# A change to a kernel

A Trainium2 kernel in raw Bass. Each change is traced through the code before it is run; then its result is given, and at the end why.

## The inputs

The reference program's inputs, by name, type and shape:

~~~text
x: float32 [2, 256, 256]
fside_BxSxS_0: float32 [2, 256, 256]
ctx_1024: float32 [2, 4096, 256]
L0_xattn_Wq: float32 [256, 256]
L0_xattn_bq: float32 [256]
L0_xattn_Wk: float32 [256, 256]
L0_xattn_bk: float32 [256]
L0_xattn_Wv: float32 [256, 256]
L0_xattn_bv: float32 [256]
L0_xattn_Wp: float32 [256, 256]
L0_xattn_bp: float32 [256]
L0_attn_q_w: float32 [256, 256]
L0_attn_q_b: float32 [256]
L0_attn_k_w: float32 [256, 256]
L0_attn_k_b: float32 [256]
L0_attn_v_w: float32 [256, 256]
L0_attn_v_b: float32 [256]
L0_attn_o_w: float32 [256, 256]
L0_attn_o_b: float32 [256]
L0_ffn_w1s: float32 [256, 1024]
L0_ffn_w2s: float32 [256, 1024]
L0_ffn_w3s: float32 [1024, 256]
L0_ffn_W1: float32 [8, 256, 1024]
L0_ffn_W2: float32 [8, 256, 1024]
L0_ffn_W3: float32 [8, 1024, 256]
L0_ffn_Wg: float32 [256, 8]
L1_xattn_w_q: float32 [256, 256]
L1_xattn_b_q: float32 [256]
L1_xattn_w_k: float32 [256, 256]
L1_xattn_b_k: float32 [256]
L1_xattn_w_v: float32 [256, 256]
L1_xattn_b_v: float32 [256]
L1_xattn_w_o: float32 [256, 256]
L1_xattn_b_o: float32 [256]
L1_attn_Wqkv: float32 [768, 256]
L1_attn_bqkv: float32 [768]
L1_attn_Wout: float32 [256, 256]
L1_attn_bout: float32 [256]
L1_attn_Wimp: float32 [1, 256]
L1_attn_bimp: float32 [1]
L1_attn_Walpha: float32 [16, 256]
L1_attn_balpha: float32 [16]
L1_attn_spike_threshold: float32 []
L1_attn_log_k: float32 [16]
L1_attn_qk_scale: float32 []
L1_ffn_W_r: float32 [256, 256]
L1_ffn_W_k: float32 [256, 256]
L1_ffn_W_v: float32 [256, 256]
L1_ffn_mu_r: float32 [256]
L1_ffn_mu_k: float32 [256]
L2_xattn_Wq: float32 [256, 256]
L2_xattn_bq: float32 [256]
L2_xattn_Aq: float32 [16, 256]
L2_xattn_Bq: float32 [256, 16]
L2_xattn_Wf: float32 [512, 256]
L2_xattn_bf: float32 [512]
L2_xattn_Af: float32 [16, 256]
L2_xattn_Bf: float32 [512, 16]
L2_xattn_Wp: float32 [256, 256]
L2_xattn_bp: float32 [256]
L2_xattn_Ap: float32 [16, 256]
L2_xattn_Bp: float32 [256, 16]
L2_attn_W_in: float32 [256, 1024]
L2_attn_conv_w: float32 [512, 1, 4]
L2_attn_conv_b: float32 [512]
L2_attn_W_x: float32 [512, 33]
L2_attn_W_dt: float32 [512, 1]
L2_attn_b_dt: float32 [512]
L2_attn_A_log: float32 [16]
L2_attn_D: float32 [512]
L2_attn_W_out: float32 [512, 256]
L2_ffn_Wg: float32 [256, 8]
L2_ffn_W1: float32 [8, 256, 1024]
L2_ffn_b1: float32 [8, 1024]
L2_ffn_W2: float32 [8, 1024, 256]
L2_ffn_b2: float32 [8, 256]
L3_xattn_q_w: float32 [256, 256]
L3_xattn_k_w: float32 [256, 256]
L3_xattn_norm_w: float32 [256]
L3_xattn_gate_w: float32 [256, 256]
L3_xattn_gate_b: float32 [256]
L3_attn_Wq: float32 [256, 512]
L3_attn_Wk: float32 [256, 512]
L3_attn_Wv: float32 [256, 512]
L3_attn_Wo: float32 [512, 256]
L3_ffn_Wq: float32 [256, 256]
L3_ffn_Wk_c: float32 [256, 64]
L3_ffn_Wv_c: float32 [256, 64]
L3_ffn_Wk: float32 [64, 256]
L3_ffn_Wv: float32 [64, 256]
L3_ffn_Wo: float32 [256, 256]
L3_ffn_W_shared_in: float32 [256, 1024]
L3_ffn_W_shared_out: float32 [512, 256]
L3_ffn_W1_shared: float32 [256, 1024]
L3_ffn_W2_experts: float32 [8, 512, 256]
L3_ffn_Wg_gate: float32 [256, 2]
L3_ffn_We_gate: float32 [256, 8]
L3_ffn_group_bias: float32 [2]
L3_ffn_expert_bias: float32 [8]
L3_ffn_norm1_w: float32 [256]
L3_ffn_norm2_w: float32 [256]
~~~

## The kernel

This version passes the check below. Parts that the changes do not touch are left out, as marked.

~~~python
from contextlib import ExitStack, contextmanager
import concourse.bass as bass
import numpy as np
from concourse import mybir
F32 = mybir.dt.float32
ACT = mybir.ActivationFunctionType
ALU = mybir.AluOpType
AX = mybir.AxisListType
P = 128
B = 2
T = 256
C = 256
H = 16
KC = C // P
NT = B * T // P
NTOK = B * T
TB = T // P
S = 4096
ST = S // P
E = 8
FF = 1024
FC = FF // P
MASKED = -1.0e30
# ... lines 24 to 32 left out
    def __init__(self, engine, done):
        self.engine, self.done, self.n = engine, done, 0
# ... lines 35 to 38 left out
class Pool:
    def __init__(self, nc, es, prefix):
        self.nc, self.es, self.prefix = nc, es, prefix
    def sb(self, name, shape, dt=F32):
        return self.es.enter_context(self.nc.sbuf_tensor(f"{self.prefix}_{name}", shape, dt))
    def ps(self, name, shape, dt=F32):
        return self.es.enter_context(self.nc.psum_tensor(f"{self.prefix}_{name}", shape, dt))
@contextmanager
def pool(nc, prefix):
    with ExitStack() as es:
        yield Pool(nc, es, prefix)
def load(nc, pairs):
    with stage(nc, "loaded_sp", "loaded_act") as (block, loaded_sp, loaded_act):
        @block.sync
        def _(sp):
            for dst, src in pairs[0::2]:
                sp.dma_start(dst, src).then_inc(loaded_sp, 16)
            sp.wait_ge(loaded_sp, 16 * len(pairs[0::2]))
        @block.scalar
        def _(act):
            for dst, src in pairs[1::2]:
                act.dma_start(dst, src).then_inc(loaded_act, 16)
            if pairs[1::2]:
                act.wait_ge(loaded_act, 16 * len(pairs[1::2]))
def normalize(nc, K, X, xn, xnT, eps, rms=False, w=None):
# ... lines 64 to 69 left out
        shift = p.sb("shift", [P, NT])
# ... lines 71 to 104 left out
            def _(act):
                act.wait_ge(var_ready, 1)
                nc.scalar.activation(sd[:], var[:], ACT.Sqrt).then_inc(sd_ready, 1)
# ... lines 108 to 114 left out
                        last = nc.tensor.transpose(psT[:, k, t * P:(t + 1) * P], xn[:, t, k * P:(k + 1) * P], K["ident"])
                last.then_inc(turned, 1)
def gemms(nc, K, jobs, ring=4):
    with pool(nc, f"gem{nc.next_id()}") as p:
        banks = p.ps("banks", [P, ring, 512])
        turn = [sum(1 for j in jobs[:n] if j[4] == jobs[n][4]) for n in range(len(jobs))]
# ... lines 121 to 123 left out
            def view(n):
                return banks[0:jobs[n][0], n % ring, 0:jobs[n][1]]
# ... lines 126 to 133 left out
                            last = nc.tensor.transpose(view(n)[:, at:at + rows.shape[0]], rows, K["ident"])
# ... lines 135 to 154 left out
def vcopy(nc, dst):
    return lambda ps, step: nc.vector.tensor_copy(dst, ps)
def scopy(nc, dst):
    return lambda ps, step: nc.scalar.copy(dst, ps)
def vadd(nc, dst, other):
    return lambda ps, step: nc.vector.tensor_tensor(dst, ps, other, ALU.add)
def vbias(nc, dst, bias):
    return lambda ps, step: nc.vector.tensor_scalar(dst, ps, bias, None, ALU.add)
def sbias(nc, dst, bias):
    return lambda ps, step: nc.scalar.activation(dst, ps, ACT.Identity, bias=bias)
def project_T(W, n_out, xT, evac, engine, cols=NTOK, kc=KC):
    return [(P, cols, [(W[:, k, m * P:(m + 1) * P], xT[:, k, 0:cols]) for k in range(kc)], evac(m), engine)
            for m in range(n_out // P)]
def project_rows(W, n_out, xT, evac, engine, bias=None, tiles=NT, kc=KC, ones=None):
    extra = [(ones, bias)] if bias is not None else []
    return [(P, n_out, [(xT[:, k, t * P:(t + 1) * P], W[:, k, 0:n_out]) for k in range(kc)] + extra, evac(t), engine)
            for t in range(tiles)]
def over_heads(x, nh):
    return x.unsqueeze(1).to_broadcast([P, nh, x.shape[1]])
def attention(nc, K, groups, nh, scale, key_tiles, mask):
    HP = P // nh
    D = HP // 2
    G = len(groups)
    PAIRS = nh // 2
    CB = key_tiles // 2
    UNITS = CB * PAIRS
    SLOTS = 3
    NP = 3
    with pool(nc, f"att{nc.next_id()}") as p:
        psS = p.ps("psS", [P, SLOTS, 2, 512])
        psO = p.ps("psO", [P, 512])
        psM = p.ps("psM", [P, 512])
        parts = p.sb("parts", [P, nh, 2 * CB])
        mpads = [p.sb(f"mpad{i}", [P, TB, P]) for i in range(2)]
        qB = p.sb("qB", [P, 2, T])
        probs = p.sb("probs", [P, NP, 2, 512])
        OT = p.sb("OT", [P, T])
        rec = p.sb("rec", [P, T])
        if mask:
            mska = p.sb("mska", [P, 2, 512])
            mskb = p.sb("mskb", [P, 2, 2, 512])
        with stage(nc, "dve_step", "scores_ready", "max_taken", "masked", "max_ready", "max_turned",
# ... lines 197 to 207 left out
                def free_slot(n):
                    if n >= SLOTS:
                        kind, g, u = order[n - SLOTS]
                        pe.wait_ge(probs_ready if kind else max_taken, g * UNITS + u + 1)
# ... lines 212 to 230 left out
                        last = nc.tensor.transpose(psM[:, t * P:(t + 1) * P], mpads[g % 2][:, t, :], K["ident"])
# ... lines 232 to 275 left out
            def _(dve):
# ... lines 277 to 287 left out
                            step(nc.vector.tensor_tensor(mska[:], src, over_heads(K["mask_q"].rearrange("p s n -> p (s n)"), 2), ALU.add))
# ... lines 289 to 302 left out
                def shift(g):
                    dve.wait_ge(max_turned, g + 1)
                    nc.vector.tensor_tensor(qB[:, g % 2, :], psM[:, 0:T], groups[g][0], ALU.add).then_inc(shifted, 1)
                def add_mask(g):
                    for u in range(UNITS):
                        n, w = place[1, g, u], g * UNITS + u
                        dve.wait_ge(scores_ready, n + 1)
                        if w >= 2:
                            dve.wait_ge(probs_ready, w - 1)
                        nc.vector.tensor_tensor(mskb[:, w % 2, :, :], psS[:, n % SLOTS, :, :],
                                                over_heads(K["mask_k"].rearrange("p s n -> p (s n)"), 2), ALU.add).then_inc(masked, 1)
                def copy_o(g):
                    dve.wait_ge(probs_used, (g + 1) * UNITS)
                    if g:
                        dve.wait_ge(out_ready, g)
                    nc.vector.tensor_copy(OT[:], psO[:, 0:T]).then_inc(o_copied, 1)
                def divide(g):
                    dve.wait_ge(sums_ready, g + 1)
                    if g:
                        dve.wait_ge(out_ready, g)
                    nc.vector.reciprocal(rec[:], psM[:, 0:T]).then_inc(sums_used, 1)
                    dve.wait_ge(sums_used, g + 1)
                    nc.vector.tensor_tensor(groups[g][3], OT[:], rec[:], ALU.mult).then_inc(out_ready, 1)
# ... lines 326 to 337 left out
            def _(act):
                for g in range(G):
                    for u in range(UNITS):
                        n, w = place[1, g, u], g * UNITS + u
                        if w >= NP:
                            act.wait_ge(probs_used, w - NP + 1)
                        if mask:
                            act.wait_ge(masked, w + 1)
                            src = mskb[:, w % 2, :, :]
                        else:
# ... lines 348 to 353 stand in the diff
        n = sum(int(np.prod(shape[1:])) for _, shape in self.specs.values())
        self.tile = p.sb("weights", [P, n])
        cut = [n * i // 4 for i in range(5)]
        load(nc, [(self.tile[:, a:b], arrays[name][:, a:b]) for a, b in zip(cut, cut[1:]) if b > a])
    def __getitem__(self, key):
        at, shape = self.specs[key]
        n = int(np.prod(shape[1:]))
        view = self.tile[0:shape[0], at:at + n]
        if len(shape) == 3:
            view = view.rearrange("p (k n) -> p k n", k=shape[1])
        return view
def add_to_residual(nc, K, X, W, attT, kc, bias):
    gemms(nc, K, project_rows(W, C, attT, lambda t: vadd(nc, X[:, t, :], X[:, t, :]), "v",
                           bias=bias, kc=kc, ones=K["ones"][0:1, :]))
def alibi_attention(nc, K, X, arrays, specs):
    with pool(nc, "l0a") as p:
        w = Weights(nc, p, "L0_attn", arrays, specs)
        xn = p.sb("xn", [P, NT, C])
        xnT = p.sb("xnT", [P, KC, NTOK])
        qT = p.sb("qT", [P, 4, NTOK])
        kT = p.sb("kT", [P, 4, NTOK])
        v = p.sb("v", [P, NT, 512])
        attT = p.sb("attT", [P, 4, NTOK])
# ... lines 377 to 385 left out
def self_attend(nc, K, qT, kT, v, attT, nh, mask, k_tokens=T):
    chunks = H // nh
    groups = []
    for b in range(B):
        for c in range(chunks):
            def values(kt, b=b, c=c):
                return v[:, b * TB + kt, c * P:(c + 1) * P]
            groups.append((qT[:, c, b * T:(b + 1) * T], kT[:, c, b * T:(b + 1) * T], values, attT[:, c, b * T:(b + 1) * T]))
    attention(nc, K, groups, nh, float(C // H) ** -0.5, TB, mask)
def turn_all(K, rows, tiles, width, evac, engine):
    return [(P, P * min(4, tiles), [("turn", rows[:, t0 + t, k * P:(k + 1) * P], t * P) for t in range(min(4, tiles))],
# ... lines 397 to 490 stand in the diff
        w = Weights(nc, p, "L2_xattn", arrays, specs)
        xn = p.sb("xn", [P, NT, C])
        xnT = p.sb("xnT", [P, KC, NTOK])
        side = p.sb("side", [P, NT, C])
        sideT = p.sb("sideT", [P, KC, NTOK])
        qT = p.sb("qT", [P, 4, NTOK])
        kT = p.sb("kT", [P, 4, NTOK])
        v = p.sb("v", [P, NT, 512])
        attT = p.sb("attT", [P, 4, NTOK])
# ... lines 500 to 509 left out
        jobs = []
        for W, Bm, lo, xT, dst, bias in ((w["q"], w["Bq"], lowq, xnT, qT, w["bq"]), (w["k"], w["Bk"], lowf, sideT, kT, w["bk"])):
# ... lines 512 to 525 left out
def complex_attention(nc, K, X, arrays, specs):
    with pool(nc, "l3a") as p:
        w = Weights(nc, p, "L3_attn", arrays, specs)
        xn = p.sb("xn", [P, NT, C])
        xnT = p.sb("xnT", [P, KC, NTOK])
        qT = p.sb("qT", [P, 8, NTOK])
        kT = p.sb("kT", [P, 8, NTOK])
        v = p.sb("v", [P, NT, 1024])
        attT = p.sb("attT", [P, 8, NTOK])
# ... lines 535 to 546 left out
        xnT = p.sb("xnT", [P, KC, NTOK])
# ... lines 548 to 587 left out
        xnT = p.sb("xnT", [P, KC, NTOK])
# ... lines 589 to 593 left out
        at = p.sb("at", [P, NT, E])
        first = p.sb("first", [P, NT])
# ... lines 596 to 701 left out
            xnT = p1.sb("xnT", [P, KC, NTOK])
# ... lines 703 to 792 left out
            R = p1.sb("R", [P, H, 512])
# ... lines 794 to 838 left out
                        step(nc.vector.tensor_tensor(A[:, h, :], A[:, h, :], K["mask_q"].rearrange("p s n -> p (s n)"), ALU.add))
# ... lines 840 to 860 left out
                    def _(act):
                        for i in range(4):
                            act.wait_ge(shifted, i + 1)
                            nc.scalar.activation(A[:, 4 * i:4 * i + 4, :], A[:, 4 * i:4 * i + 4, :], ACT.Exp).then_inc(exp_ready, 1)
# ... lines 865 to 882 left out
        xnT = p.sb("xnT", [P, KC, NTOK])
# ... lines 884 to 895 left out
        cx = p.sb("cx", [P, ST, C])
        cxT = p.sb("cxT", [P, KC, S])
# ... lines 898 to 926 left out
                    def _(act):
                        act.wait_ge(top_ready, 2)
                        nc.scalar.activation(sc[:], sc[:], ACT.Exp, bias=top[:, 0:1], scale=1.0 / 16.0, accum_out=tot[:]).then_inc(exp_ready, 1)
                        act.wait_ge(exp_ready, 1)
# ... lines 931 to 943 left out
def state_space(nc, K, X, arrays, specs):
    DI = 2 * C
    CH = DI // P
    NS = 16
# ... lines 948 to 950 left out
        xnT = p.sb("xnT", [P, KC, NTOK])
# ... lines 952 to 956 left out
        raw = p.sb("raw", [P, CH, NTOK])
# ... lines 958 to 987 left out
            def _(act):
                step = Steps(act, act_step)
                step(nc.scalar.activation(delta[:], raw[:], ACT.Abs))
                step(nc.scalar.activation(delta[:], delta[:], ACT.Exp, scale=-1.0))
                nc.scalar.activation(delta[:], delta[:], ACT.Ln, bias=K["ones"][:, 0:1]).then_inc(soft_ready, 1)
# ... lines 993 to 1017 left out
                            last = nc.tensor.matmul(ps[:, s % 2, :], K["ident"][0:n, r:r + 1].to_broadcast([n, P]), xp[:, :], start=True, stop=True)
# ... lines 1019 to 1026 left out
                            nc.tensor.matmul(psY[:, m, :], K["ident"], hc[:, i % 3, :], start=s == 0, stop=s == NS - 1).then_inc(summed, 1)
                @block.scalar
                def _(act):
                    for i in range(NS * CH):
                        if i >= 3:
                            act.wait_ge(states_ready, 2 * (i - 2))
                        nc.scalar.activation(decay[:, i % 3, :], delta[:, i % CH, :], ACT.Exp, scale=A[:, i // CH:i // CH + 1]).then_inc(decay_ready, 1)
# ... lines 1034 to 1061 left out
                        step(nc.vector.scalar_tensor_tensor(out=yT[:, m, :], in0=xs[:, m, :], scalar=w["D"][:, m:m + 1], in1=psY[:, m, :],
                                                            op0=ALU.mult, op1=ALU.add))
# ... lines 1064 to 1069 left out
        xnT = p.sb("xnT", [P, KC, NTOK])
        W1 = [p.sb(f"W1_{i}", [P, KC, FF]) for i in range(2)]
        W2 = [p.sb(f"W2_{i}", [P, FC, C]) for i in range(2)]
        score = p.sb("score", [P, E, NT])
# ... lines 1074 to 1076 left out
        scores = p.sb("scores", [P, E, NTOK])
# ... lines 1078 to 1096 left out
                    nc.vector.scalar_tensor_tensor(out=junk[:, 1, :], in0=scores[:, e, :], scalar=score[:, e, t:t + 1], in1=w["before"][:, t, :],
                                                   op0=ALU.is_equal, op1=ALU.mult, accum_out=same[:, e, t:t + 1]).then_inc(counted, 1)
# ... lines 1099 to 1104 left out
        place = p.sb("place", [P, NT, P])
# ... lines 1106 to 1108 left out
        rows = p.sb("rows", [P, C])
# ... lines 1110 to 1140 left out
                                last = nc.tensor.transpose(psP[:, t, :], place[:, t, :], K["ident"])
# ... lines 1142 to 1155 left out
                            nc.tensor.matmul(psR[:, :], K["ones"][0:1, :], b2[0:1, i * C:(i + 1) * C], start=False, stop=True).then_inc(rows_ready, 1)
# ... lines 1157 to 1214 left out
            xnT = p1.sb("xnT", [P, KC, NTOK])
            lowk = p1.sb("lowk", [64, 1, NTOK])
            lowv = p1.sb("lowv", [64, 1, NTOK])
            qT = p1.sb("qT", [P, 4, NTOK])
            kT = p1.sb("kT", [P, 4, NTOK])
            v = p1.sb("v", [P, NT, 512])
            attT = p1.sb("attT", [P, 4, NTOK])
# ... lines 1222 to 1268 left out
            def _(dve):
                nc.vector.tensor_tensor(X[:], X[:], s1[:], ALU.add).then_inc(added, 1)
                dve.wait_ge(added, 1)
def group_weights(nc, p, logit, gate):
    G, EG = 2, E // 2
    names = ("gmax", "gsum", "gp", "emax", "esum", "ep", "prob", "rank", "cmp")
    shapes = ((P, NT), (P, NT), (P, NT, G), (P, NT, G), (P, NT, G), (P, NT, E), (P, NT, E), (P, NT, E), (P, NT, E))
    gmax, gsum, gp, emax, esum, ep, prob, rank, cmp = (p.sb(n, list(s)) for n, s in zip(names, shapes))
    with stage(nc, "dve_step", "shifted", "exp_ready") as (block, dve_step, shifted, exp_ready):
        @block.scalar
        def _(act):
            act.wait_ge(shifted, 2)
            nc.scalar.activation(gp[:], gp[:], ACT.Exp).then_inc(exp_ready, 1)
            nc.scalar.activation(ep[:], ep[:], ACT.Exp).then_inc(exp_ready, 1)
        @block.vector
        def _(dve):
# ... lines 1285 to 1296 left out
            V.tensor_tensor(by_group(ep), by_group(ep), each(flat(emax), EG), ALU.subtract).then_inc(shifted, 1)
# ... lines 1298 to 1332 left out
    ("L3_ffn", rope_and_groups),
]
def build(nc, x, out, arrays, specs, layers=None):
    with pool(nc, "top") as p:
        X = p.sb("X", [P, NT, C])
# ... lines 1338 to 1343 stand in the diff
                layer(nc, K, X, arrays, specs)
        with stage(nc, "stored") as (block, stored):
            @block.sync
            def _(sp):
                for t in range(NT):
                    sp.dma_start(out[t // TB, (t % TB) * P:(t % TB + 1) * P, :], X[:, t, :]).then_inc(stored, 16)
                sp.wait_ge(stored, 16 * NT)
def chunks(w):
    k, n = w.shape
    if k <= P:
        return w.reshape(k, 1, n)
    return w.reshape(k // P, P, n).transpose(1, 0, 2)
def pad_heads(w, d=16, fill=0.0):
    lead = w.shape[:-1]
    out = np.zeros(lead + (w.shape[-1] // d, 2 * d), np.float32)
    out[..., :d] = w.reshape(lead + (-1, d))
    out[..., d] = fill
    return out.reshape(lead + (-1,))
def column(v):
    return v.reshape(-1, P).T
def row(v):
    return v.reshape(1, -1)
# ... lines 1366 to 1377 left out
def constants():
    i = np.arange(P)
    q, k = np.arange(T)[:, None], np.arange(T)[None, :]
    mask_q = np.where(k <= q, 0.0, MASKED).astype(np.float32)
    return {
        "ident": np.eye(P, dtype=np.float32),
# ... lines 1384 to 1389 stand in the diff
def alibi_tables():
    slopes = np.array([2.0 ** (-8.0 / H) * (2.0 ** (-8.0 / H)) ** i for i in range(H)], np.float32)
    pos = np.tile(np.arange(T, dtype=np.float32), B)
    q = np.zeros((H, 32, NTOK), np.float32)
    k = np.zeros((H, 32, NTOK), np.float32)
# ... lines 1395 to 1399 left out
def layouts(i):
# ... lines 1401 to 1403 left out
    return {
        "consts": constants(),
        "L0_attn": {
            "q": chunks(pad_heads(i["L0_attn_q_w"].T)), "k": chunks(pad_heads(i["L0_attn_k_w"].T)),
            "v": chunks(pad_heads(i["L0_attn_v_w"].T)), "o": chunks(pad_heads(i["L0_attn_o_w"]).T),
            "bq": column(pad_heads(i["L0_attn_q_b"])), "bk": column(pad_heads(i["L0_attn_k_b"], fill=1.0)),
            "bv": row(pad_heads(i["L0_attn_v_b"], fill=1.0)), "bo": row(i["L0_attn_o_b"]),
# ... lines 1411 to 1426 stand in the diff
        },
        "L1_attn": {
            "qk": chunks(i["L1_attn_Wqkv"][:2 * C].T), "v": chunks(i["L1_attn_Wqkv"][2 * C:].T), "o": chunks(i["L1_attn_Wout"].T),
            "gates": chunks(np.concatenate([i["L1_attn_Walpha"], i["L1_attn_Wimp"]]).T),
# ... lines 1431 to 1484 left out
    at, spec = 0, {}
# ... lines 1486 to 1492 left out
    arrays, specs = {}, {}
    for name, blocks in layouts(inputs).items():
        if layers is not None and name not in layers and name != "consts":
            continue
        arrays[name], specs[name] = pack(blocks)
# ... lines 1498 to 1514 left out
    arrays, specs = lay_out({k: _np.asarray(v) for k, v in inputs.items()})
# ... lines 1516 to 1520 left out
~~~

## The check

Each version is built for the chip and then run in the instruction-level simulator with its race detector on. The run must end, and the outputs must be finite and agree with the reference within bounds. A version can fail by a data race, a semaphore race, a deadlock, NaN or inf, wrong values, a read of memory that it has not written, or a refusal by the build. The simulator fills memory that was never written with NaN and refuses most reads of bytes that still belong to an earlier tile. The race detector takes semaphore waits and drains, with what follows from them, as order. Queue order serves between TensorE's matmuls and transposes, except in the row-tile case below; on another engine it does not order a compute instruction's write after an earlier compute instruction's read, whatever the distance. It also counts as data races, when nothing orders them, two engines on one PSUM bank and 32-partition quadrant, reads included; two matmuls from different row tiles of one tiling mode into one bank and quadrant; and two Pool instructions in which different Q7 cores both read or both write the same 16 partitions, the cores being counted from each operand's start partition. A wait on an engine's compute instruction covers its earlier compute instructions. Most reads of SBUF or PSUM bytes last written under another tensor's name are refused, padding included.

## Change 1, to the kernel above

~~~diff
--- before.py
+++ after.py
@@ -348,6 +348,331 @@
                             act.wait_ge(scores_ready, n + 1)
                             src = psS[:, n % SLOTS, :, :]
                         nc.scalar.activation(probs[:, w % NP, :, :], src, ACT.Exp, scale=scale).then_inc(probs_ready, 1)
+BF16 = mybir.dt.bfloat16
+Q_PARTS = (0, 0, 0, 1, 1, 2)
+K_PARTS = (0, 1, 2, 0, 1, 0)
+D = C // H
+STACK = 6 * D
+SHIFT = STACK
+PLAIN_ROWS = STACK + 3
+def store_parts(nc, K, jobs):
+    with pool(nc, f"prt{nc.next_id()}") as p:
+        RING = 4
+        banks = p.ps("banks", [P, RING, 512])
+        left = p.sb("left", [P, RING, 512])
+        parts = p.sb("parts", [P, RING, 3, 512], BF16)
+        with stage(nc, "product_ready", "first_ready", "rest_ready", "second_ready", "third_ready", "stored") as \
+                (block, product_ready, first_ready, rest_ready, second_ready, third_ready, stored):
+            @block.tensor
+            def _(pe):
+                for n, (m, w, terms, _, _) in enumerate(jobs):
+                    if n >= RING:
+                        pe.wait_ge(rest_ready, n - RING + 1)
+                    for i, term in enumerate(terms):
+                        if term[0] == "turn":
+                            _, rows, at = term
+                            last = nc.tensor.transpose(banks[0:m, n % RING, at:at + rows.shape[0]], rows, K["ident"])
+                        else:
+                            last = nc.tensor.matmul(banks[0:m, n % RING, 0:w], *term, start=i == 0, stop=i == len(terms) - 1)
+                    last.then_inc(product_ready, 1)
+            @block.scalar
+            def _(act):
+                for n, (m, w, _, bias, _) in enumerate(jobs):
+                    act.wait_ge(product_ready, n + 1)
+                    if n >= RING:
+                        act.wait_ge(stored, 16 * (n - RING + 1))
+                    dst, src = parts[0:m, n % RING, 0, 0:w], banks[0:m, n % RING, 0:w]
+                    if bias is None:
+                        nc.scalar.copy(dst, src).then_inc(first_ready, 1)
+                    else:
+                        nc.scalar.activation(dst, src, ACT.Identity, bias=bias).then_inc(first_ready, 1)
+            @block.vector
+            def _(dve):
+                def third(n):
+                    m, w = jobs[n][0:2]
+                    dve.wait_ge(second_ready, n + 1)
+                    nc.vector.tensor_tensor(parts[0:m, n % RING, 2, 0:w], left[0:m, n % RING, 0:w], parts[0:m, n % RING, 1, 0:w],
+                                            ALU.subtract).then_inc(third_ready, 1)
+                for n, (m, w, _, bias, _) in enumerate(jobs):
+                    dve.wait_ge(first_ready, n + 1)
+                    if n >= RING:
+                        dve.wait_ge(third_ready, n - RING + 1)
+                    dst, src, first = left[0:m, n % RING, 0:w], banks[0:m, n % RING, 0:w], parts[0:m, n % RING, 0, 0:w]
+                    if bias is None:
+                        nc.vector.tensor_tensor(dst, src, first, ALU.subtract).then_inc(rest_ready, 1)
+                    else:
+                        nc.vector.scalar_tensor_tensor(out=dst, in0=src, scalar=bias, in1=first, op0=ALU.add, op1=ALU.subtract).then_inc(rest_ready, 1)
+                    if n:
+                        third(n - 1)
+                third(len(jobs) - 1)
+            @block.gpsimd
+            def _(gp):
+                for n, (m, w, _, _, _) in enumerate(jobs):
+                    gp.wait_ge(rest_ready, n + 1)
+                    nc.gpsimd.tensor_copy(parts[0:m, n % RING, 1, 0:w], left[0:m, n % RING, 0:w]).then_inc(second_ready, 1)
+            @block.sync
+            def _(sp):
+                for n, (m, w, _, _, dst) in enumerate(jobs):
+                    sp.wait_ge(third_ready, n + 1)
+                    sp.dma_start(dst, parts[0:m, n % RING, :, 0:w]).then_inc(stored, 16)
+                sp.wait_ge(stored, 16 * len(jobs))
+K_RUNS = (3, 2, 1)
+def key_pieces(dst, scratch, h, cols):
+    at, out = 0, []
+    for m in K_RUNS:
+        out.append((dst[at:at + m * D].rearrange("(s d) n -> s d n", d=D), scratch[0:m, h * D:(h + 1) * D, cols]))
+        at += m * D
+    return out
+def query_pieces(dst, scratch, cols):
+    return [(dst[i * D:(i + 1) * D], scratch[part, :, cols].rearrange("(h d) n -> d h n", d=D)) for i, part in enumerate(Q_PARTS)]
+class LongItem:
+    heads = 1
+    def __init__(self, n, key_tiles, q, qB, k, v):
+        self.n, self.key_tiles, self.q, self.qB, self.k, self.v = n, key_tiles, q, qB, k, v
+        self.full = key_tiles // 8
+        self.tail = key_tiles % 8
+        self.units = -(-key_tiles // 4)
+        self.parts = self.full + (1 if self.tail else 0)
+    def maxima(self, s):
+        if s < TB * self.full:
+            t, c = s // self.full, s % self.full
+            q = self.q[:, t * P:(t + 1) * P]
+            mms = [(i * 512, q, self.k[:, c * 1024 + i * 512:c * 1024 + (i + 1) * 512]) for i in range(2)]
+            return mms, (lambda ps: ps, lambda parts: parts[:, t, c:c + 1])
+        w = self.tail * P
+        mms = [(t * 512, self.q[:, t * P:(t + 1) * P], self.k[:, self.full * 1024:self.full * 1024 + w]) for t in range(TB)]
+        return mms, (lambda ps: ps.rearrange("p (t n) -> p t n", t=TB)[:, :, 0:w], lambda parts: parts[:, :, self.full])
+    def tiles(self, s):
+        return range(4 * s, min(4 * s + 4, self.key_tiles))
+    def scores(self, s):
+        return [(i * T, self.k[:, kt * P:(kt + 1) * P], self.qB) for i, kt in enumerate(self.tiles(s))]
+    def values(self, s):
+        return [(i * T, self.v(kt), kt % 4, kt < 4, kt >= self.key_tiles - 4) for i, kt in enumerate(self.tiles(s))]
+    def combine(self):
+        return [("comb", self.n % 4)]
+class PairItem:
+    heads = 2
+    units = 1
+    parts = 1
+    def __init__(self, n, q, qB, k, v):
+        self.n, self.q, self.qB2, self.k, self.v = n, q, qB, k, v
+        self.qB = qB
+    def maxima(self, s):
+        mms = [(j * 512 + t * T, self.q[:, j * T + t * P:j * T + (t + 1) * P], self.k[:, j * T:(j + 1) * T])
+               for j in range(2) for t in range(TB)]
+        return mms, (lambda ps: ps.rearrange("p (i n) -> p i n", n=T), lambda parts: parts[:, :, 0])
+    def scores(self, s):
+        return [(j * 512 + kt * T, self.k[:, j * T + kt * P:j * T + (kt + 1) * P], self.qB2[:, j * T:(j + 1) * T])
+                for j in range(2) for kt in range(TB)]
+    def values(self, s):
+        return [(j * 512 + kt * T, self.v(j, kt), 2 * j + kt, True, True) for j in range(2) for kt in range(TB)]
+    def combine(self):
+        return [(f"comb{j}", (2 * self.n + j) % 4) for j in range(2)]
+def stacked_attention(nc, K, items, outs, scale, mask=False, key_loads=None, lead=2):
+    N, n = len(items), items[0].units
+    G = N * n
+    COLS = items[0].heads * TB
+    PARTS = items[0].parts
+    GROUP = 4 // items[0].heads
+    R = items[0].qB.shape[0]
+    SLOTS, NP, MR = 3, 3, 4
+    ahead = n + lead
+    order = [("max", a) for a in range(min(ahead, G))]
+    for g in range(G):
+        if g + ahead < G:
+            order.append(("max", g + ahead))
+        order.append(("score", g))
+    place = {unit: i for i, unit in enumerate(order)}
+    with pool(nc, f"sta{nc.next_id()}") as p:
+        psS = p.ps("psS", [P, SLOTS, 1024])
+        psO = p.ps("psO", [P, 2, T])
+        psM = p.ps("psM", [P, 512])
+        parts = p.sb("parts", [P, COLS, PARTS])
+        neg = p.sb("neg", [P, COLS])
+        rest = p.sb("rest", [P, COLS])
+        split = p.sb("split", [P, MR, COLS, 3], BF16)
+        probs = p.sb("probs", [P, NP, 1024])
+        OT = p.sb("OT", [P, T])
+        NT4 = p.sb("NT4", [P, T])
+        rec = p.sb("rec", [P, T])
+        if mask:
+            mska = p.sb("mska", [P, 1024])
+            mskb = p.sb("mskb", [P, 2, 1024])
+        with stage(nc, "dve_step", "unit_ready", "max_taken", "masked", "max_split", "max_turned", "shifted", "probs_ready",
+                   "probs_used", "o_copied", "combined", "n_copied", "sums_ready", "sums_read", "out_ready",
+                   "keys0", "keys1", "keys2") as \
+                (block, dve_step, unit_ready, max_taken, masked, max_split, max_turned, shifted, probs_ready,
+                 probs_used, o_copied, combined, n_copied, sums_ready, sums_read, out_ready, *keys):
+            def group_of(h):
+                return h // GROUP
+            @block.sync
+            def _(sp):
+                if key_loads is None:
+                    return
+                for i in range(N):
+                    if i >= 3:
+                        sp.wait_ge(unit_ready, place["score", (i - 2) * n - 1] + 1)
+                    for dst, src in key_loads(i):
+                        sp.dma_start(dst, src).then_inc(keys[i % 3], 16)
+            @block.tensor
+            def _(pe):
+                def free_slot(at):
+                    if at >= SLOTS:
+                        kind, u = order[at - SLOTS]
+                        pe.wait_ge(max_taken if kind == "max" else (masked if mask else probs_ready), u + 1)
+                def emit(kind, u):
+                    at = place[kind, u]
+                    free_slot(at)
+                    item, s = items[u // n], u % n
+                    mms = item.maxima(s)[0] if kind == "max" else item.scores(s)
+                    for col, lhsT, rhs in mms:
+                        last = nc.tensor.matmul(psS[:, at % SLOTS, col:col + rhs.shape[1]], lhsT, rhs, start=True, stop=True)
+                    last.then_inc(unit_ready, 1)
+                def maxima(u):
+                    if key_loads is not None and u % n == 0:
+                        i = u // n
+                        pe.wait_ge(keys[i % 3], 16 * len(key_loads(i)) * (i // 3 + 1))
+                    emit("max", u)
+                def values(u):
+                    pe.wait_ge(probs_ready, u + 1)
+                    for col, v, group, first, final in items[u // n].values(u % n):
+                        last = nc.tensor.matmul(psO[32 * group:32 * group + 32, 0, :], v, probs[:, u % NP, col:col + T],
+                                                start=first, stop=final)
+                    last.then_inc(probs_used, 1)
+                def combine(h):
+                    pe.wait_ge(o_copied, h + 1)
+                    for comb, row in items[h].combine():
+                        last = nc.tensor.matmul(psO[32 * row:32 * row + 32, 1, :], K[comb], OT[:], start=True, stop=True)
+                    last.then_inc(combined, 1)
+                    if (h + 1) % GROUP == 0:
+                        g = group_of(h)
+                        pe.wait_ge(n_copied, g + 1)
+                        pe.wait_ge(shifted, min(h + 2 + (n == 1), N))
+                        nc.tensor.matmul(psM[:, 0:T], K["sel32"], NT4[:], start=True, stop=True).then_inc(sums_ready, 1)
+                def turn(h):
+                    pe.wait_ge(max_split, h + 1)
+                    done = group_count(h - 1)
+                    if done:
+                        pe.wait_ge(sums_read, done)
+                    if h:
+                        pe.wait_ge(shifted, h)
+                    for c in range(COLS):
+                        last = nc.tensor.matmul(psM[SHIFT:SHIFT + 3, c * P:(c + 1) * P], split[:, h % MR, c, :], K["ident16"], start=True, stop=True)
+                    last.then_inc(max_turned, 1)
+                def group_count(h):
+                    last_combined = ((h + 1) * n - 2) // n - 1 if h >= 0 else -1
+                    return max(0, (last_combined + 1) // GROUP)
+                for u in range(min(ahead, G)):
+                    maxima(u)
+                turn(0)
+                for g in range(G):
+                    if g + ahead < G:
+                        maxima(g + ahead)
+                    if g % n == 0:
+                        pe.wait_ge(shifted, g // n + 1)
+                    emit("score", g)
+                    if g >= 1:
+                        h = (g - 1) // n
+                        if (g - 1) % n == 0 and h:
+                            combine(h - 1)
+                        values(g - 1)
+                    if (g + 1) % n == 0 and (g + 1) // n < N:
+                        turn((g + 1) // n)
+                if n == 1 and N > 1:
+                    combine(N - 2)
+                values(G - 1)
+                combine(N - 1)
+            @block.vector
+            def _(dve):
+                step = Steps(dve, dve_step)
+                def take(u):
+                    at = place["max", u]
+                    dve.wait_ge(unit_ready, at + 1)
+                    item = items[u // n]
+                    view, into = item.maxima(u % n)[1]
+                    src = psS[:, at % SLOTS, :]
+                    if mask:
+                        if u:
+                            dve.wait_ge(max_split, u)
+                        nc.vector.tensor_tensor(mska[:].rearrange("p (j n) -> p j n", j=2), src.rearrange("p (j n) -> p j n", j=2),
+                                                over_heads(K["mask_q"].rearrange("p s n -> p (s n)"), 2), ALU.add).then_inc(max_taken, 1)
+                        dve.wait_ge(max_taken, u + 1)
+                        src = mska[:]
+                        step(nc.vector.tensor_reduce(into(parts), view(src), AX.X, ALU.max))
+                    else:
+                        nc.vector.tensor_reduce(into(parts), view(src), AX.X, ALU.max).then_inc(max_taken, 1)
+                    if (u + 1) % n == 0:
+                        h = u // n
+                        dve.wait_ge(max_taken, u + 1)
+                        if h >= MR:
+                            dve.wait_ge(max_turned, h - MR + 1)
+                        m = split[:, h % MR, :, :]
+                        step(nc.vector.tensor_reduce(neg[:], parts[:], AX.X, ALU.max, negate=True))
+                        step(nc.vector.tensor_copy(m[:, :, 0], neg[:]))
+                        step(nc.vector.tensor_tensor(rest[:], neg[:], m[:, :, 0], ALU.subtract))
+                        step(nc.vector.tensor_copy(m[:, :, 1], rest[:]))
+                        nc.vector.tensor_tensor(m[:, :, 2], rest[:], m[:, :, 1], ALU.subtract).then_inc(max_split, 1)
+                def shift(h):
+                    dve.wait_ge(max_turned, h + 1)
+                    nc.vector.tensor_copy(items[h].qB[SHIFT:SHIFT + 3, :], psM[SHIFT:SHIFT + 3, 0:COLS * P]).then_inc(shifted, 1)
+                def copy_o(h):
+                    dve.wait_ge(probs_used, (h + 1) * n)
+                    if h:
+                        dve.wait_ge(combined, h)
+                    nc.vector.tensor_copy(OT[:], psO[:, 0, :]).then_inc(o_copied, 1)
+                def divide(h):
+                    g = group_of(h)
+                    dve.wait_ge(combined, h + 1)
+                    if g:
+                        dve.wait_ge(out_ready, g)
+                    nc.vector.tensor_copy(NT4[:], psO[:, 1, :]).then_inc(n_copied, 1)
+                    dve.wait_ge(sums_ready, g + 1)
+                    nc.vector.reciprocal(rec[:], psM[:, 0:T]).then_inc(sums_read, 1)
+                    dve.wait_ge(sums_read, g + 1)
+                    dve.wait_ge(n_copied, g + 1)
+                    nc.vector.tensor_tensor(outs[g], NT4[:], rec[:], ALU.mult).then_inc(out_ready, 1)
+                def mask_scores(g):
+                    dve.wait_ge(unit_ready, place["score", g] + 1)
+                    if g >= 2:
+                        dve.wait_ge(probs_ready, g - 1)
+                    nc.vector.tensor_tensor(mskb[:, g % 2, :].rearrange("p (j n) -> p j n", j=2),
+                                            psS[:, place["score", g] % SLOTS, :].rearrange("p (j n) -> p j n", j=2),
+                                            over_heads(K["mask_k"].rearrange("p s n -> p (s n)"), 2), ALU.add).then_inc(masked, 1)
+                for u in range(min(ahead, G)):
+                    take(u)
+                shift(0)
+                for g in range(G):
+                    h = (g - 1) // n
+                    ends = g >= 1 and (g - 1) % n == 0 and h
+                    if ends:
+                        copy_o(h - 1)
+                    if g + ahead < G:
+                        take(g + ahead)
+                    if mask:
+                        mask_scores(g)
+                    if ends and h % GROUP == 0:
+                        divide(h - 1)
+                    if (g + 1) % n == 0 and (g + 1) // n < N:
+                        shift((g + 1) // n)
+                if n == 1 and N > 1:
+                    copy_o(N - 2)
+                    if (N - 1) % GROUP == 0:
+                        divide(N - 2)
+                copy_o(N - 1)
+                divide(N - 1)
+            @block.scalar
+            def _(act):
+                for g in range(G):
+                    if g >= NP:
+                        act.wait_ge(probs_used, g - NP + 1)
+                    cols = T * len(items[g // n].values(g % n))
+                    if mask:
+                        act.wait_ge(masked, g + 1)
+                        src = mskb[:, g % 2, 0:cols]
+                    else:
+                        act.wait_ge(unit_ready, place["score", g] + 1)
+                        src = psS[:, place["score", g] % SLOTS, 0:cols]
+                    nc.scalar.activation(probs[:, g % NP, 0:cols], src, ACT.Exp, scale=scale).then_inc(probs_ready, 1)
 class Weights:
     def __init__(self, nc, p, name, arrays, specs):
         self.specs = specs[name]
@@ -397,94 +722,100 @@
              evac(k, t0), engine) for t0 in range(0, tiles, 4) for k in range(width // P)]
 def cross_attention(nc, K, X, arrays, specs, name):
     raw = name == "L0_xattn"
+    KT = ST + (TB if raw else 0)
+    scrq = nc.dram_tensor(f"{name}_queries", (3, C, NTOK), BF16, kind="Internal").ap()
+    scrk = nc.dram_tensor(f"{name}_keys", (3, C, KT * P), BF16, kind="Internal").ap()
     with pool(nc, name) as p:
         w = Weights(nc, p, name, arrays, specs)
-        KT = ST + (TB if raw else 0)
-        qT = p.sb("qT", [P, 4 * NTOK])
         attT = p.sb("attT", [P, 4 * NTOK])
-        cx = p.sb("cx", [P, ST, C])
-        qc = p.sb("qc", [P, T])
-        oc = p.sb("oc", [P, T])
-        kc = p.sb("kc", [P, KT * P])
-        vc = p.sb("vc", [P, KT, P])
+        V = p.sb("V", [P, KT, 512])
+        V4 = V[:].rearrange("p t (h d) -> p t h d", h=H)
+        qA = p.sb("qA", [PLAIN_ROWS, H, T], BF16)
+        qB = p.sb("qB", [PLAIN_ROWS, H, T], BF16)
+        oc = p.sb("oc", [P, 4, T])
         with pool(nc, name + "q") as p1:
             xn = p1.sb("xn", [P, NT, C])
             xnT = p1.sb("xnT", [P, KC, NTOK])
             normalize(nc, K, X, xn, xnT, 1e-5)
-            gemms(nc, K, project_T(w["q"], 512, xnT, lambda m: vbias(nc, qT[:, m * NTOK:(m + 1) * NTOK], w["bq"][:, m:m + 1]), "v"))
-        if raw:
-            sk = p.sb("sk", [P, 4 * NTOK])
-            sv = p.sb("sv", [P, NT * 512])
-            with pool(nc, name + "s") as p1:
-                side = p1.sb("side", [P, NT, C])
-                sideT = p1.sb("sideT", [P, KC, NTOK])
-                load(nc, [(side[:, t, :], arrays["fside"][t // TB, (t % TB) * P:(t % TB + 1) * P, :]) for t in range(NT)])
-                gemms(nc, K, turn_all(K, side, NT, C, lambda k, t0: vcopy(nc, sideT[:, k, :]), "v"))
-                gemms(nc, K, project_T(w["k"], 512, sideT, lambda m: vbias(nc, sk[:, m * NTOK:(m + 1) * NTOK], w["bk"][:, m:m + 1]), "v")
-                      + project_rows(w["v"], 512, sideT, lambda t: scopy(nc, sv[:, t * 512:(t + 1) * 512]), "s",
-                                     bias=w["bv"], ones=K["ones"][0:1, :]))
-        else:
-            cxT = p.sb("cxT", [P, KC, S])
-            wk = p.sb("wk", [P, KC, P])
-            wv = p.sb("wv", [P, KC, P])
-            bk = p.sb("bk", [P, 1])
-            bv = p.sb("bv", [1, P])
-        with stage(nc, "cleared") as (block, cleared):
+            store_parts(nc, K, [(P, NTOK, [(w["q"][:, k, m * P:(m + 1) * P], xnT[:, k, :]) for k in range(KC)], w["bq"][:, m:m + 1],
+                                 scrq[:, m * P:(m + 1) * P, :].rearrange("s p n -> p s n")) for m in range(KC)])
+        with stage(nc, "cleared", "qcleared") as (block, cleared, qcleared):
             @block.vector
             def _(dve):
-                nc.vector.memset(vc[:], 0.0).then_inc(cleared, 1)
+                nc.vector.memset(V[:], 0.0).then_inc(cleared, 1)
                 dve.wait_ge(cleared, 1)
-                nc.vector.memset(vc[:].rearrange("p t (h d) -> p t h d", h=4)[:, :, :, 16], 1.0).then_inc(cleared, 1)
+                nc.vector.memset(V4[:, :, :, D], 1.0).then_inc(cleared, 1)
                 dve.wait_ge(cleared, 2)
+            @block.gpsimd
+            def _(gp):
+                nc.gpsimd.memset(qA[SHIFT:SHIFT + 3], 0.0).then_inc(qcleared, 1)
+                gp.wait_ge(qcleared, 1)
         with nc.Fori(0, B) as b:
-            ctx_b = arrays["ctx"][bass.ds(b, 1)].rearrange("o (p n) c -> p (o n) c", p=P)
-            load(nc, [(cx[:, n:n + 8, :], ctx_b[:, n:n + 8, :]) for n in range(0, ST, 8)])
-            if not raw:
-                gemms(nc, K, [job for n in range(0, ST, 4) for job in (
-                    (P, 512, [("turn", cx[:, n + t, 0:P], t * P) for t in range(4)], vcopy(nc, cxT[:, 0, n * P:(n + 4) * P]), "v"),
-                    (P, 512, [("turn", cx[:, n + t, P:C], t * P) for t in range(4)], scopy(nc, cxT[:, 1, n * P:(n + 4) * P]), "s"))])
-            with nc.Fori(0, 4) as c:
-                with stage(nc, "staged") as (block, staged):
-                    @block.vector
-                    def _(dve):
-                        nc.vector.tensor_copy(qc[:], qT[:, bass.ds(c * NTOK + b * T, T)]).then_inc(staged, 1)
-                        if raw:
-                            nc.vector.tensor_copy(kc[:, S:S + T], sk[:, bass.ds(c * NTOK + b * T, T)]).then_inc(staged, 1)
-                            for t in range(TB):
-                                nc.vector.tensor_copy(vc[:, ST + t, :], sv[:, bass.ds((b * TB + t) * 512 + c * P, P)]).then_inc(staged, 1)
-                            for j in range(4):
-                                nc.vector.tensor_copy(vc[:, 0:ST, 32 * j:32 * j + 16],
-                                                      cx[:, :, bass.ds(c * 64 + j * 16, 16)]).then_inc(staged, 1)
-                            dve.wait_ge(staged, 8)
-                        else:
-                            for k in range(KC):
-                                nc.vector.tensor_copy(wk[:, k, :], w["k"][:, k, bass.ds(c * P, P)]).then_inc(staged, 1)
-                                nc.vector.tensor_copy(wv[:, k, :], w["v"][:, k, bass.ds(c * P, P)]).then_inc(staged, 1)
-                            nc.vector.tensor_copy(bk[:], w["bk"][:, bass.ds(c, 1)]).then_inc(staged, 1)
-                            nc.vector.tensor_copy(bv[:], w["bv"][:, bass.ds(c * P, P)]).then_inc(staged, 1)
-                            dve.wait_ge(staged, 7)
+            with pool(nc, name + "b") as p1:
+                cx = p1.sb("cx", [P, ST, C])
+                ctx_b = arrays["ctx"][bass.ds(b, 1)].rearrange("o (p n) c -> p (o n) c", p=P)
+                loads = [(cx[:, n:n + 8, :], ctx_b[:, n:n + 8, :]) for n in range(0, ST, 8)]
                 if raw:
-                    gemms(nc, K, [(P, 512, [("turn", vc[:, n + t, :], t * P) for t in range(4)],
-                                   (scopy if n % 8 else vcopy)(nc, kc[:, n * P:(n + 4) * P]), "s" if n % 8 else "v")
-                                  for n in range(0, ST, 4)])
+                    side = p1.sb("side", [P, TB, C])
+                    sideT = p1.sb("sideT", [P, KC, T])
+                    loads.append((side[:], arrays["fside"][bass.ds(b, 1)].rearrange("o (t p) c -> p (o t) c", p=P)))
+                cols = bass.ds(b * T, T)
+                load(nc, loads + query_pieces(qA, scrq, cols) + query_pieces(qB, scrq, cols))
+                def keys_at(k, n, m):
+                    return scrk[:, k * P:(k + 1) * P, n * P:(n + m) * P].rearrange("s p n -> p s n")
+                def into_values(t):
+                    return lambda ps, step: nc.vector.tensor_copy(V4[:, t, :, 0:D], ps.rearrange("p (h d) -> p h d", h=H))
+                ones = K["ones"][0:1, :]
+                if raw:
+                    gemms(nc, K, turn_all(K, side, TB, C, lambda k, t0: vcopy(nc, sideT[:, k, :]), "v"))
+                    gemms(nc, K, project_rows(w["v"], C, sideT, lambda t: into_values(ST + t), "v", bias=w["bv"], tiles=TB, ones=ones))
+                    with stage(nc, "by_dve", "by_act", "by_pool") as (block, by_dve, by_act, by_pool):
+                        cuts = (0, ST * 3 // 8, ST * 3 // 4, ST)
+                        def piece(i):
+                            s = slice(cuts[i], cuts[i + 1])
+                            return V4[:, s, :, 0:D], cx[:, s, :].rearrange("p t (h d) -> p t h d", h=H)
+                        @block.vector
+                        def _(dve):
+                            nc.vector.tensor_copy(*piece(0)).then_inc(by_dve, 1)
+                            dve.wait_ge(by_dve, 1)
+                        @block.scalar
+                        def _(act):
+                            nc.scalar.copy(*piece(1)).then_inc(by_act, 1)
+                            act.wait_ge(by_act, 1)
+                        @block.gpsimd
+                        def _(gp):
+                            nc.gpsimd.tensor_copy(*piece(2)).then_inc(by_pool, 1)
+                            gp.wait_ge(by_pool, 1)
+                    store_parts(nc, K, [(P, 512, [("turn", cx[:, n + t, k * P:(k + 1) * P], t * P) for t in range(4)], None, keys_at(k, n, 4))
+                                        for n in range(0, ST, 4) for k in range(KC)]
+                                + [(P, T, [(w["k"][:, k, m * P:(m + 1) * P], sideT[:, k, :]) for k in range(KC)], w["bk"][:, m:m + 1],
+                                    keys_at(m, ST, TB)) for m in range(KC)])
                 else:
-                    ones = K["ones"][0:1, :]
-                    jobs = []
-                    for n in range(0, ST, 4):
-                        jobs.append((P, 512, [(wk[:, k, :], cxT[:, k, n * P:(n + 4) * P]) for k in range(KC)],
-                                     sbias(nc, kc[:, n * P:(n + 4) * P], bk[:, 0:1]), "s"))
-                        jobs.append((P, 512, [term for t in range(4) for term in (
-                            (cxT[:, 0, (n + t) * P:(n + t + 1) * P], wv[:, 0, :], t * P, True, False),
-                            (cxT[:, 1, (n + t) * P:(n + t + 1) * P], wv[:, 1, :], t * P, False, False),
-                            (ones, bv[:], t * P, False, True))],
-                            vcopy(nc, vc[:, n:n + 4, :].rearrange("p t d -> p (t d)")), "v"))
-                    gemms(nc, K, jobs)
-                attention(nc, K, [(qc[:], kc[:], lambda kt: vc[:, kt, :], oc[:])], 4, 0.25, KT, False)
-                with stage(nc, "kept") as (block, kept):
-                    @block.vector
-                    def _(dve):
-                        nc.vector.tensor_copy(attT[:, bass.ds(c * NTOK + b * T, T)], oc[:]).then_inc(kept, 1)
-                        dve.wait_ge(kept, 1)
+                    cxT = p1.sb("cxT", [P, KC, S])
+                    gemms(nc, K, [job for n in range(0, ST, 4) for job in (
+                        (P, 512, [("turn", cx[:, n + t, 0:P], t * P) for t in range(4)], vcopy(nc, cxT[:, 0, n * P:(n + 4) * P]), "v"),
+                        (P, 512, [("turn", cx[:, n + t, P:C], t * P) for t in range(4)], scopy(nc, cxT[:, 1, n * P:(n + 4) * P]), "s"))])
+                    gemms(nc, K, project_rows(w["v"], C, cxT, into_values, "v", bias=w["bv"], tiles=ST, ones=ones))
+                    store_parts(nc, K, [(P, 512, [(w["k"][:, k, m * P:(m + 1) * P], cxT[:, k, n * P:(n + 4) * P]) for k in range(KC)],
+                                         w["bk"][:, m:m + 1], keys_at(m, n, 4)) for n in range(0, ST, 4) for m in range(KC)])
+            with pool(nc, name + "a") as p1:
+                kst = [p1.sb(f"kst{i}", [PLAIN_ROWS, KT * P], BF16) for i in range(3)]
+                with stage(nc, "ones_ready") as (block, ones_ready):
+                    @block.gpsimd
+                    def _(gp):
+                        for t in kst:
+                            nc.gpsimd.memset(t[SHIFT:SHIFT + 3], 1.0).then_inc(ones_ready, 1)
+                        gp.wait_ge(ones_ready, 3)
+                items = [LongItem(h, KT, qA[:, h, :], qB[:, h, :], kst[h % 3],
+                                  lambda kt, h=h: V[:, kt, 32 * h:32 * h + 32]) for h in range(H)]
+                stacked_attention(nc, K, items, [oc[:, g, :] for g in range(4)], 0.25,
+                                  key_loads=lambda i: key_pieces(kst[i % 3], scrk, i, slice(0, KT * P)))
+            with stage(nc, "kept") as (block, kept):
+                @block.vector
+                def _(dve):
+                    for g in range(4):
+                        nc.vector.tensor_copy(attT[:, bass.ds(b * T + g * NTOK, T)], oc[:, g, :]).then_inc(kept, 1)
+                    dve.wait_ge(kept, 4)
         add_to_residual(nc, K, X, w["o"], attT[:].rearrange("p (c n) -> p c n", c=4), 4, w["bo"])
 def lora_attention(nc, K, X, arrays, specs):
     with pool(nc, "l2x") as p:
@@ -1338,6 +1669,13 @@
         const = Weights(nc, p, "consts", arrays, specs)
         K = {k: const[k] for k in specs["consts"]}
         K["sel"] = {32: K["sel32"], 64: K["sel64"]}
+        ident16 = p.sb("ident16", [P, P], BF16)
+        K["ident16"] = ident16[:]
+        with stage(nc, "converted") as (block, converted):
+            @block.vector
+            def _(dve):
+                nc.vector.tensor_copy(ident16[:], K["ident"]).then_inc(converted, 1)
+                dve.wait_ge(converted, 1)
         load(nc, [(X[:, t, :], x[t // TB, (t % TB) * P:(t % TB + 1) * P, :]) for t in range(NT)])
         for name, layer in LAYERS:
             if layers is None or name in layers:
@@ -1384,6 +1722,9 @@
         "sel32": (i[:, None] == i[None, :] // 32 * 32 + 16).astype(np.float32),
         "sel64": (i[:, None] == i[None, :] // 64 * 64 + 32).astype(np.float32),
         "ones": np.ones((P, P), np.float32),
+        "comb": (i[:, None] % 32 == i[None, :32]).astype(np.float32),
+        "comb0": ((i[:, None] % 32 == i[None, :32]) & (i[:, None] < 64)).astype(np.float32),
+        "comb1": ((i[:, None] % 32 == i[None, :32]) & (i[:, None] >= 64)).astype(np.float32),
         "mask_q": chunks(mask_q),
         "mask_k": chunks(np.ascontiguousarray(mask_q.T)),
     }
@@ -1411,16 +1752,12 @@
             "q_table": q_table, "k_table": k_table,
         },
         "L0_xattn": {
-            "q": chunks(pad_heads(i["L0_xattn_Wq"])), "k": chunks(pad_heads(i["L0_xattn_Wk"])),
-            "v": chunks(pad_heads(i["L0_xattn_Wv"])), "o": chunks(pad_heads(i["L0_xattn_Wp"].T).T),
-            "bq": column(pad_heads(i["L0_xattn_bq"])), "bk": column(pad_heads(i["L0_xattn_bk"], fill=1.0)),
-            "bv": row(pad_heads(i["L0_xattn_bv"], fill=1.0)), "bo": row(i["L0_xattn_bp"]),
+            "q": chunks(i["L0_xattn_Wq"]), "k": chunks(i["L0_xattn_Wk"]), "v": chunks(i["L0_xattn_Wv"]), "o": chunks(pad_heads(i["L0_xattn_Wp"].T).T),
+            "bq": column(i["L0_xattn_bq"]), "bk": column(i["L0_xattn_bk"]), "bv": row(i["L0_xattn_bv"]), "bo": row(i["L0_xattn_bp"]),
         },
         "L1_xattn": {
-            "q": chunks(pad_heads(i["L1_xattn_w_q"].T)), "k": chunks(pad_heads(i["L1_xattn_w_k"].T)),
-            "v": chunks(pad_heads(i["L1_xattn_w_v"].T)), "o": chunks(pad_heads(i["L1_xattn_w_o"]).T),
-            "bq": column(pad_heads(i["L1_xattn_b_q"])), "bk": column(pad_heads(i["L1_xattn_b_k"], fill=1.0)),
-            "bv": row(pad_heads(i["L1_xattn_b_v"], fill=1.0)), "bo": row(i["L1_xattn_b_o"]),
+            "q": chunks(i["L1_xattn_w_q"].T), "k": chunks(i["L1_xattn_w_k"].T), "v": chunks(i["L1_xattn_w_v"].T), "o": chunks(pad_heads(i["L1_xattn_w_o"]).T),
+            "bq": column(i["L1_xattn_b_q"]), "bk": column(i["L1_xattn_b_k"]), "bv": row(i["L1_xattn_b_v"]), "bo": row(i["L1_xattn_b_o"]),
         },
         "L0_ffn": {
             "gate": chunks(i["L0_ffn_Wg"]), "iota_less": np.broadcast_to(np.arange(E, dtype=np.float32) - E, (P, 1, E)),
~~~

### Trace

1. Hunks in order.
 - `store_parts`: a 4-bank PSUM ring, with `left` and bf16 `parts` rings; semaphores `product_ready`, `first_ready`, `rest_ready`, `second_ready`, `third_ready` and `stored`.
 - `key_pieces` and `query_pieces`: DMA views between DRAM scratch and SBUF.
 - `LongItem`, `PairItem`, `stacked_attention`: `psS` 3×1024 fp32, `psO`, `psM`, `split`, `probs`, and `keys0` to `keys2`.
 - `cross_attention`: DRAM scratch `scrq` and `scrk`; `V`, `qA`, `qB`, `kst`; the inner loop over `c` goes.
 - `build`: `ident16`. Constants: `comb`, `comb0`, `comb1`. Layouts: unpadded q, k and v.

2. PSUM and operands. `psS` takes 3×4096 B = 6 banks, `psO` 2×256×4 = 2048 B is one bank and `psM` is one, 8 in all. `store_parts` takes 4 banks after other pools close. The max turn writes `psM[96:99]`, a legal column tile, from bf16 `split` and bf16 `ident16`. `ident16` is converted and waited for before any layer. No GpSimd operand is in PSUM: it copies `left` to `parts`, both SBUF.

3. Space at its widest, L1 (KT = 32): `V` 65536, `qA`+`qB` 16384, `attT` 8192, `oc` 4096, `X` 4096, `cx` and `cxT` 65536, `store_parts` 8192+12288. That is 184320 B, with layer weights near 12.3 KB and constants on top. The Trainium skill's SBUF page leaves about 208 KiB usable, so the printed terms leave room.

4. `store_parts` PSUM ring. Job 4 reuses bank 0: PE waits `rest_ready` ≥ 1. DVE's read of bank 0 incremented it, after waiting `first_ready` ≥ 1, which ScalarE's read of the bank raised. Both readers are thus finished, and they never read the bank together.

5. `left` ring. DVE at job 4 waits `third_ready` ≥ 1. `third(0)` waited `second_ready` ≥ 1, so Pool's read of `left` slot 0 is over too. Closed.

6. `parts` ring. The last reader of slot 0 is the DMA of job 0. Before job 4 overwrites it, ScalarE does `act.wait_ge(stored, 16 * (n - RING + 1))`, which is `stored` ≥ 16. Pool's and DVE's writes to planes 1 and 2 follow through `first_ready` and `rest_ready`. Which increments can reach 16? SP's loop is `sp.wait_ge(third_ready, n + 1)`, then `sp.dma_start(...).then_inc(stored, 16)`, with no wait on `stored` until the end.

7. First trips of step 6. Job 1's product, first, rest, second and third parts need nothing from DMA 0: slot 1 is fresh. So DMA 1 can be issued while DMA 0 runs, and DMAs 2 and 3 likewise. All four add to the one semaphore `stored`. The Trainium skill's DMA page says completion is not FIFO per issuing engine, that engines post partial increments, and that two in-flight DMAs sharing a semaphore let a threshold pass before the earlier one has finished; it asks for one semaphore per in-flight slot.

8. Does the wait actually run? The query call has KC = 2 jobs, so n never reaches 4, and its final `16 * 2` covers everything. The key call has 8×2 = 16 jobs in L1, and 18 in L0 with `raw`. At n = 4 the wait is 16 with up to 64 pending; at n = 10 it is 112 with DMAs up to 9 possibly issued, total 160; at n = 17 it is 224 against up to 272. Each threshold can be met by increments of later DMAs. Does another line hold SP back? `third_ready` n+1 depends on ScalarE's job n, which waits only for DMA n-4, so up to four stay in flight. Nothing printed closes it. By contrast `keys[i % 3]` has a semaphore per slot, and its wait counts every DMA of the item.

9. `key_pieces`. `dst[0:48].rearrange("(s d) n -> s d n", d=D)` has `s` stepping 16 partitions and `d` one partition, so a non-leading dimension walks partitions on the SBUF side. The skill's DMA rules say such a pattern builds and mis-addresses on the chip, since the DGE takes the partition from dim 0 alone. `s` and `d` do fold into one uniform partition step, but the source `scratch[0:m, h*D:(h+1)*D, cols]` does not fold alike. Whether the builder splits it is not on the printed lines; a second open hazard, reached after the key stores. `query_pieces` leaves its destination as plain partitions, which is fine.

10. Attention schedule for L0: KT = 34, n = 9, full = 4, tail = 2, ahead = 11, G = 144. Maxima units 0 to 7 cover t×c, unit 8 the tail. Values use groups kt%4 with start for kt < 4 and stop for kt ≥ 30, one per group.

11. `psO` sharing. At g = 10 PE runs `combine(0)` after `o_copied` ≥ 1, before `values(9)`. Its start clears the bank's bits when head 0's sums are complete. For h = 3, PE waits `n_copied` before moving on, so DVE's read of `psO[:, 1]` does not meet the next values. `psM`: `turn(5)` waits `sums_read` ≥ 1 (group_count(4) = (45-2)//9-1 = 3, then 4//4 = 1) and `shifted` ≥ 5; `combine(3)` waits `shifted` ≥ 5, which DVE's iteration 35 gives. No cycle.

12. Key slots: SP for item 3 waits item 0's last score, g = 8; PE asks for item 3 at g = 16. No deadlock. `split` slots wait `max_turned`; `rest` reuse is covered because the later `max_taken` wait covers earlier DVE instructions.

13. First writers: `qA[96:99]` is zeroed by Pool, `qB[96:99]` written by `shift` before its score, `kst[96:99]` set to one, rows 0 to 95 loaded by DMA. `V` is cleared whole, then column 16 set. Closed.

14. Weighing. The one certain structural fault is the ScalarE wait on `stored`, with up to four DMAs adding to that semaphore; it exists in both cross layers from job 4 of the first key call. The SBUF view of step 9 comes later and depends on unseen handling. The forecast is that the detector reports a wait that different increments can meet; the chance left is that it treats one queue's stores as ordered.

Verdict before the run: it fails with a semaphore race (chance of passing: 30 in 100).

### Result

The version was refused by the build.

~~~text
AssertionError: Cannot rearrange SBTensorHandle or PSumTensorHandle across different partitions
  line 508, in stacked_attention: @block.sync
  line 515, in _: for dst, src in key_loads(i):
  line 812, in <lambda>: key_loads=lambda i: key_pieces(kst[i % 3], scrk, i, slice(0, KT * P)))
  line 423, in key_pieces: out.append((dst[at:at + m * D].rearrange("(s d) n -> s d n", d=D), scratch[0:m, h * D:(h + 1) * D, cols]))
~~~

## Trying a fix

Step 9 found the refused view. For item 0's first run, m = 3, `dst[at:at + m * D].rearrange("(s d) n -> s d n", d=D)` splits partitions 0 to 47 of `kst[0]` into `s` and `d`, which the builder forbids. `key_pieces` set it off. A repair can give each 16-partition stack its own plain destination, as `query_pieces` does, with one piece per entry of `K_PARTS`. Steps 6 to 8 hold too: ScalarE's wait `16 * (n - RING + 1)` on `stored` at job 4 can be met by increments of DMAs 1 to 3. The build stopped before that could show, so the patch mends it as well: one `stored` semaphore per ring slot.

~~~diff
--- before.py
+++ after.py
@@ -362,6 +362,7 @@
         left = p.sb("left", [P, RING, 512])
         parts = p.sb("parts", [P, RING, 3, 512], BF16)
-        with stage(nc, "product_ready", "first_ready", "rest_ready", "second_ready", "third_ready", "stored") as \
-                (block, product_ready, first_ready, rest_ready, second_ready, third_ready, stored):
+        with stage(nc, "product_ready", "first_ready", "rest_ready", "second_ready", "third_ready",
+                   "stored0", "stored1", "stored2", "stored3") as \
+                (block, product_ready, first_ready, rest_ready, second_ready, third_ready, *stored):
             @block.tensor
             def _(pe):
@@ -381,5 +382,5 @@
                     act.wait_ge(product_ready, n + 1)
                     if n >= RING:
-                        act.wait_ge(stored, 16 * (n - RING + 1))
+                        act.wait_ge(stored[n % RING], 16 * (n // RING))
                     dst, src = parts[0:m, n % RING, 0, 0:w], banks[0:m, n % RING, 0:w]
                     if bias is None:
@@ -415,13 +416,9 @@
                 for n, (m, w, _, _, dst) in enumerate(jobs):
                     sp.wait_ge(third_ready, n + 1)
-                    sp.dma_start(dst, parts[0:m, n % RING, :, 0:w]).then_inc(stored, 16)
-                sp.wait_ge(stored, 16 * len(jobs))
-K_RUNS = (3, 2, 1)
+                    sp.dma_start(dst, parts[0:m, n % RING, :, 0:w]).then_inc(stored[n % RING], 16)
+                for i in range(min(RING, len(jobs))):
+                    sp.wait_ge(stored[i], 16 * len(jobs[i::RING]))
 def key_pieces(dst, scratch, h, cols):
-    at, out = 0, []
-    for m in K_RUNS:
-        out.append((dst[at:at + m * D].rearrange("(s d) n -> s d n", d=D), scratch[0:m, h * D:(h + 1) * D, cols]))
-        at += m * D
-    return out
+    return [(dst[i * D:(i + 1) * D], scratch[part, h * D:(h + 1) * D, cols]) for i, part in enumerate(K_PARTS)]
 def query_pieces(dst, scratch, cols):
     return [(dst[i * D:(i + 1) * D], scratch[part, :, cols].rearrange("(h d) n -> d h n", d=D)) for i, part in enumerate(Q_PARTS)]
~~~

Six plain pieces per item fill rows 0 to 95 in `K_PARTS` order, and PE's count follows `len(key_loads(i))`. In `store_parts`, job n's increment on its slot comes after ScalarE's wait for job n-4, so no later store can meet that wait; the last waits count every store. Space is unchanged and three semaphores are added. The attention schedule and the L1 space total have not yet been run, so another hidden fault remains the main risk. Chance of passing: 62 in 100.

The patched version passed the check.

The run confirms the plain 16-partition slices and the per-slot `stored` semaphores together; neither hunk was tested alone, and the patched version was not run on a chip. The patch cures the refusal. It gives up the grouping of `K_RUNS`: an item now takes six key DMAs where three were planned. Up to four stores may still be in flight. SP could instead wait for each store before issuing the next, which would lose that overlap.

## Why change 1 failed

The deciding rule comes from the message: a view of an SBUF or PSUM handle may not be split across partitions. The Trainium skill's DMA page says that an SBUF-side pattern whose non-leading dimension steps whole partitions builds and mis-addresses; this builder refused it already. Before the change, keys stayed on chip in `kc`, and the printed loads left the partition dimension of their SBUF destinations whole.

On a chip. The build refuses this version, so no program exists and nothing reaches a chip.

The trace in hindsight. Step 9 found the line, but left it as "a second open hazard, reached after the key stores". The key stores are traced earlier too, but a race in them can show only in a run. `key_loads(i)` is called while the `@block.sync` body is traced, so a refusal there precedes every simulated race. Whether `s` and `d` fold into one step was beside the point: the printed pattern itself splits dim 0 of an SBUF tensor. Step 14 then ranked a run-time fault above a build-time one.

The shared `stored` semaphore of steps 6 to 8 is a sound concern: the increments of later stores are ordered neither after ScalarE's wait nor after the increments which that wait counts. No race report for it exists, since no version with that semaphore was run past the build. The patched version does not have it: it increments `stored[n % RING]`, and a slot's next store is issued only after ScalarE's wait for the one before.

To carry over. When a change adds a `rearrange` on a view of an SBUF or PSUM tensor, for a DMA or for any other instruction, check whether it splits the partition dimension; this builder refuses that while tracing, ahead of any race in the run.
